# A change to a kernel

A Trainium2 kernel in raw Bass. Each change is traced through the code before it is run; then its result is given, and at the end why.

## The inputs

From the reference program:

~~~python
kernel_name = 'mk_flamingo_gated_d2_seqx_r8_5a30d8'
~~~

The reference program's inputs, by name, type and shape:

~~~text
x: float32 [4, 256, 256]
ctx_2048: float32 [4, 256, 256]
g_xattn: float32 [2]
g_ffn: float32 [2]
L0_xattn_Wq: float32 [256, 256]
L0_xattn_bq: float32 [256]
L0_xattn_Wkv: float32 [256, 512]
L0_xattn_bkv: float32 [512]
L0_xattn_Wp: float32 [256, 256]
L0_xattn_bp: float32 [256]
L0_ffn_router_weight: float32 [32, 256]
L0_ffn_e_bias: float32 [32]
L0_ffn_Wg: float32 [32, 176, 256]
L0_ffn_Wu: float32 [32, 176, 256]
L0_ffn_Wd: float32 [32, 256, 176]
L0_ffn_sWg: float32 [352, 256]
L0_ffn_sWu: float32 [352, 256]
L0_ffn_sWd: float32 [256, 352]
L1_ffn_gate_w: float32 [256, 32]
L1_ffn_wg: float32 [32, 256, 96]
L1_ffn_wu: float32 [32, 256, 96]
L1_ffn_wd: float32 [32, 96, 256]
L1_ffn_sg: float32 [256, 192]
L1_ffn_su: float32 [256, 192]
L1_ffn_sd: float32 [192, 256]
~~~

## The kernel

This version passes the check below. Parts that the changes do not touch are left out, as marked.

~~~python
from contextlib import ExitStack
import concourse.bass as bass
from concourse import mybir
F32 = mybir.dt.float32
F32R = mybir.dt.float32r
F16 = mybir.dt.float16
BF16 = mybir.dt.bfloat16
I32 = mybir.dt.int32
U32 = mybir.dt.uint32
ALU = mybir.AluOpType
ACT = mybir.ActivationFunctionType
AX = mybir.AxisListType
P = 128
T = 1024
NT = T // P
D = 256
# ... lines 17 to 34 left out
HEADS1, HD1 = 8, 32
SCALE1 = HD1 ** -0.5
PER_TILE = P // HD1
PAIRS1 = NT * PER_TILE // 2
A1_RING = 4
EXPERTS = 32
# ... lines 41 to 47 left out
EPS = 1e-5
XS_RING, Y_RING, Y2_RING, IDX = 8, 4, 4, 4
class Chain:
    def __init__(self, engine, done):
        self.engine, self.done, self.count = engine, done, 0
# ... lines 53 to 56 left out
def build(nc, a):
    ctx = ExitStack()
    with ctx:
        def sb(name, shape, dt=F32, stack=ctx):
            return stack.enter_context(nc.sbuf_tensor(name, shape, dt))
        def sem(name):
            return ctx.enter_context(nc.semaphore(name))
        psum = ctx.enter_context(nc.psum_tensor("psum", [P, 8, BANK], F32))
        def bank(b, n=1):
            return psum[:, b:b + n, :].rearrange("p b n -> p (b n)")
# ... lines 67 to 70 left out
        xn = xaug[:, :, 0:D]
# ... lines 72 to 83 left out
        tgate = sb("tgate", [P, 4])
        ident = sb("ident", [P, P])
# ... lines 86 to 93 left out
        a1pT = (oT[:, :, :].rearrange("p k t -> p (k t)").rearrange("p (j k m) -> p j k m", j=PER_TILE, k=2),
                osb_v[:, :].rearrange("p (j k m) -> p j k m", j=PER_TILE, k=2))
        stats = sb("stats", [P, NT, 6])
        mv = sb("mv", [P, NT, 2])
        rstd = sb("rstd", [P, NT])
        shift = sb("shift", [P, NT])
        half = sb("half", [P, NT])
# ... lines 101 to 133 left out
        both = sb("both", [P, IDX, 2, EXPERTS])
# ... lines 135 to 142 left out
        before = sb("before", [P, P])
        ones = sb("ones", [P, P])
# ... lines 145 to 153 left out
        at = {"k": 0, "q": 0}
# ... lines 155 to 164 left out
        with ExitStack() as prep:
# ... lines 166 to 177 left out
            inv = sb("inv", [P, NT * HEADS0], F32, prep)
# ... lines 179 to 184 left out
        W = sb("W", [P, 44 * 2 * D])
# ... lines 186 to 188 left out
        ybuf = sb("ybuf", [P, Y_RING, D])
        xTs = sb("xTs", [P, 2, KD, P])
        sg = sb("sg", [P, 2, 176])
        h = sb("h", [P, 2, 176])
        hT = sb("hT", [P, 2, D])
# ... lines 194 to 203 stand in the diff
        def mm3(pe, out, l_hi, l_lo, r_hi, r_lo, start=True, stop=True, **kw):
# ... lines 205 to 225 stand in the diff
            "dve", "pool", "ident", "wkv_hi", "wkv_lo", "wq_hi", "wq_lo", "ctx_hi", "ctx_lo", "stats",
            "rstd", "xn", "k_ps", "k_sb", "v_ps", "v_sb", "x_ps", "x_hi", "x_lo", "q_ps", "q_sb",
            "hat", "high", "rest", "mid", "low", "rows", "st_ps", "st_a", "st_d", "v_inv", "vi", "gate", "vt_ps", "v16", "zeros")}
        padded = [sem(f"padded{i}") for i in range(2)]
        FIRST_ACT, FIRST_DVE = 9, 12
        STACK_ON_ACT = [i < FIRST_ACT or i >= FIRST_DVE and i % 5 in (0, 2) for i in range(2 * HEADS0)]
        def stack_copied(i):
            mine = STACK_ON_ACT[i]
            return c1["st_a" if mine else "st_d"], sum(1 for v in STACK_ON_ACT[:i + 1] if v == mine)
# ... lines 235 to 244 left out
        with nc.Block() as block:
            @block.sync
            def _(sp):
# ... lines 248 to 262 left out
                for layer in range(2):
                    sp.dma_start(xs_dram[layer].rearrange("(e s) n -> s e n", s=SEG)[0:P],
                                 zeros[:, :].unsqueeze(1).to_broadcast([P, EXPERTS, ROW])).then_inc(padded[layer], 16)
            @block.gpsimd
            def _(pool):
# ... lines 268 to 273 left out
                pool.tensor_copy(ident16[:, :], ident[:, :]).then_inc(c1["ident"], 1)
                pool.tensor_copy(identb[:, :], ident[:, :]).then_inc(c1["ident"], 1)
# ... lines 276 to 291 left out
                pool.wait_ge(c1["xn"], NT)
# ... lines 293 to 309 left out
            def _(act):
                act.dma_start(wkv_raw, a["Wkv"].rearrange("(k p) n -> p k n", p=P)).then_inc(ld["wkv"], 16)
                act.wait_ge(c1["ident"], 1)
                act.activation(warm[:, :], half[:, :], ACT.Copy)
                act.wait_ge(ld["wkv"], 16)
                act.activation(wkv_hi[:, :, :], wkv_raw, ACT.Copy).then_inc(c1["wkv_hi"], 1)
                act.wait_ge(ld["ctxT"], 32)
                for k in range(KD):
                    act.activation(actT_hi[:, k, :], ctxT[:, k, :], ACT.Copy).then_inc(c1["ctx_hi"], 1)
                act.wait_ge(ld["wq"], 16)
                act.activation(wq_hi[:, :, :], wq_raw, ACT.Copy).then_inc(c1["wq_hi"], 1)
# ... lines 321 to 323 left out
                act.activation(tgate[:, :], gates[:, :], ACT.Tanh).then_inc(c1["gate"], 1)
                act.wait_ge(ld["b"], 80)
                for c in range(KD):
                    for n in range(NH):
                        u = c * NH + n
                        act.wait_ge(c1["v_ps"], u + 1)
                        act.activation(vT[:, c, n * BANK:(n + 1) * BANK], bank(2 + u % 2), ACT.Identity,
                                       bias=bv_c[:, c:c + 1]).then_inc(c1["v_sb"], 1)
                for k in range(KD):
                    for n in range(NH):
                        u = k * NH + n
                        act.wait_ge(c1["x_ps"], u + 1)
                        act.activation(actT_hi[:, k, n * BANK:(n + 1) * BANK], bank(4 + u),
                                       ACT.Copy).then_inc(c1["x_hi"], 1)
                act.wait_ge(c1["hat"], 1)
                act.activation(k_rows[:, :, 0, :], tokh, ACT.Copy).then_inc(c1["high"], 1)
                act.wait_ge(c1["rest"], 1)
                act.activation(k_rows[:, :, 1, :], tokh2, ACT.Copy).then_inc(c1["mid"], 1)
                def stacks(first, last):
                    for i in range(first, last):
                        if STACK_ON_ACT[i]:
                            act.wait_ge(c1["st_ps"], i + 1)
                            stack_out(lambda o, p_: act.activation(o, p_, ACT.Copy), i).then_inc(c1["st_a"], 1)
                stacks(0, FIRST_ACT)
                act.wait_ge(c1["hat"], 2)
                act.activation(q_rows[:, :, 0, :], tokh, ACT.Copy).then_inc(c1["high"], 1)
                act.wait_ge(c1["rest"], 2)
                act.activation(q_rows[:, :, 3, :], tokh2, ACT.Copy).then_inc(c1["mid"], 1)
# ... lines 352 to 435 left out
            def _(pe):
# ... lines 437 to 461 left out
                pe.wait_ge(c1["ident"], 2)
                pe.wait_ge(c1["xn"], NT)
# ... lines 464 to 506 left out
        SHARED = (3, 2)
# ... lines 508 to 511 left out
        for layer in range(2):
# ... lines 513 to 541 left out
        UNIT = [slice(2 * u, 2 * u + 2) for u in range(NT // 2)]
# ... lines 543 to 556 left out
        c2 = {n: sem("c2_" + n) for n in ("max", "scores", "exp", "p16", "out_ps", "rden", "osb")}
        pT_in = [sem(f"c2_pT_in{i}") for i in range(PT_RING)]
        cn = [{n: sem(f"cn{i}_" + n) for n in ("stats", "rstd", "xn")} for i in range(3)]
        chain = {n: sem("chain_" + n) for n in ("dve", "pool")}
        cp = {n: sem("cp_" + n) for n in (
            "o_ps", "o_sb", "y_ps", "x", "x_ps", "x_sb", "route_ps", "route_sb", "mask", "rank_ps", "ranked", "placed",
            "rep", "rep_ps", "tab")}
        scattered = [sem(f"scattered{i}") for i in range(2)]
        cw = {n: sem("cw_" + n) for n in ("shared", "gu0", "gu1", "down1")}
# ... lines 566 to 582 stand in the diff
            return slice(2 * u * P, (2 * u + 2) * P)
        def tile_cols(t):
            return slice(t * P, (t + 1) * P)
        with nc.Block() as block:
            @block.sync
            def _(sp):
                def turn(s):
                    sp.wait_ge(c2["p16"], s + 1)
                    if s >= PT_RING:
                        sp.wait_ge(c2["out_ps"], s - PT_RING + 1)
                    sp.dma_start_transpose(pT[:, s % PT_RING, :, :], p16[:, s % P_RING, :]).then_inc(pT_in[s % PT_RING], 16)
                def tiles_in(layer, first, n, done):
                    src = wffn[layer][SHARED[layer] + first:SHARED[layer] + first + n, :, 0:2 * D]
                    at = slice(first * 2 * D, (first + n) * 2 * D)
                    sp.dma_start(W[:, at].rearrange("p (j n) -> p j n", j=n), src.rearrange("j p n -> p j n")).then_inc(done, 16)
# ... lines 598 to 600 left out
                def table_of(layer, b):
                    n = min(IDX, BLOCKS[layer] - b)
                    _, rows = nc.values_load_multi_w_load_instructions(
                        tab[0:1, 0, b:b + n], engines=(mybir.EngineType.SP,), min_val=0, max_val=EXPERTS * SEG - P)
                    if layer == 1:
                        return [(r, None) for r in rows]
                    _, experts = nc.values_load_multi_w_load_instructions(
                        tab[0:1, 1, b:b + n], engines=(mybir.EngineType.SP,), min_val=0, max_val=EXPERTS - 1)
                    return list(zip(rows, experts))
                def block_in(layer, b, row, expert):
                    slot = b % XS_RING
# ... lines 612 to 614 left out
                    sp.dma_start(xs[:, slot, :], xs_dram[layer][bass.DynSlice(row, P), :]).then_inc(xs_in[slot], 16)
                    if layer == 0:
                        if b >= XS_RING:
                            sp.wait_ge(cf["down"], unit_of_block(b - XS_RING) + 1)
                        rows = wffn[0][SHARED[0]:, :, 2 * D:].rearrange("j (e c s) n -> j e c s n", e=EXPERTS, s=2)
                        for half in range(2):
                            sp.dma_start(dn[slot][half * TILES[0]:(half + 1) * TILES[0], :, :],
                                         rows[:, bass.DynSlice(expert, 1), :, half, :].rearrange("j e c n -> j (e c) n")
# ... lines 623 to 639 stand in the diff
                shared_in(0)
                loaded = 0
                for s in range(STEPS):
                    turn(s)
                    if s in (70, 86):
                        sp.wait_ge(c2["scores"], STEPS // 2)
                        tiles_in(0, 16 + (s - 70) // 4, 4, cw["gu0"])
                        loaded += 1
                sp.wait_ge(c2["scores"], STEPS)
                for first in (0, 4, 8, 12, 24, 28, 32, 36, 40):
                    if first == 32:
                        sp.wait_ge(c2["out_ps"], STEPS)
# ... lines 652 to 662 left out
                sp.wait_ge(cx["pT_ps"], 2 * PAIRS1)
                sp.wait_ge(cf["sum"], NT)
                down1 = wffn[1][SHARED[1]:, :, 2 * D:].rearrange("j (e r) n -> j r e n", r=ROWS)
                for r in range(ROWS):
                    sp.dma_start(dn1[r * TILES[1]:(r + 1) * TILES[1], :, :], down1[:, r, :, :]).then_inc(cw["down1"], 16)
                blocks_in(1)
                layer_out(1)
# ... lines 670 to 680 stand in the diff
            @block.tensor
            def _(pe):
                def scores(s):
                    t, head = step_at(s)
                    if s >= S_RING:
                        pe.wait_ge(c2["exp"], s - S_RING + 1)
# ... lines 687 to 689 left out
                    last.then_inc(c2["scores"], 1)
                def attend(s):
# ... lines 692 to 700 left out
                    last.then_inc(c2["out_ps"], 1)
                def o_transposed(u):
                    pe.wait_ge(c2["osb"], 2 * u + 2)
                    if u == NT // 2 - 1:
                        pe.wait_ge(c2["exp"], STEPS)
# ... lines 706 to 721 left out
                def x_transposed(layer, u):
                    pe.wait_ge(cn[2 * layer]["xn"], 2 * u + 2)
                    if layer == 1:
                        pe.wait_ge(cp["ranked"], turn_no(1, u) - 1)
                    ps = bank(post_bank(layer, u))
                    for k in range(KD):
                        for i in range(2):
                            last = pe.transpose(ps[:, k * D + i * P:k * D + (i + 1) * P], xn[:, 2 * u + i, k * P:(k + 1) * P],
                                                ident[:, :])
                    last.then_inc(cp["x_ps"], 1)
                def route(layer, u):
                    pe.wait_ge(cp["x_sb"], turn_no(layer, u))
                    ps = bank(post_bank(layer, u))
                    for i in range(2):
                        for k in range(KD):
                            last = pe.matmul(ps[:, i * EXPERTS:(i + 1) * EXPERTS], xT[:, k, tile_cols(2 * u + i)],
                                             rw[:, layer, k, :], start=k == 0, stop=k == KD - 1)
                    last.then_inc(cp["route_ps"], 1)
                def rank(layer, u):
                    pe.wait_ge(cp["mask"], turn_no(layer, u))
                    first, second = mask[:, 2 * u, :], mask[:, 2 * u + 1, :]
                    one, two, total = [bank(post_bank(layer, u))[:, i * EXPERTS:(i + 1) * EXPERTS] for i in range(3)]
# ... lines 744 to 747 left out
                    pe.matmul(total, ones[:, :], second, start=False, stop=True).then_inc(cp["rank_ps"], 1)
                def spread(layer):
                    pe.wait_ge(cp["rep"], layer + 1)
                    if layer == 1:
                        pe.wait_ge(cx["pT_a"], PAIRS1)
# ... lines 753 to 756 left out
                def x_block_transposed(q):
                    layer, _, b, _ = units[q]
                    n = block_no(q)
                    slot = b % XS_RING
                    pe.wait_ge(xs_in[slot], 16 * ring_turn(layer, b, XS_RING))
# ... lines 762 to 841 left out
                def scores1(n):
                    t = n // 2
                    pe.wait_ge(ld["ctok"], 16)
                    pe.wait_ge(cn[1]["xn"], t + 1)
                    if n >= 2:
                        pe.wait_ge(cx["exp"], n - 1)
# ... lines 848 to 853 left out
                    last.then_inc(cx["scores"], 1)
                def turn1(n, u):
                    if u == 0:
                        pe.wait_ge(cx["exp"], n + 1)
                        pe.wait_ge(cx["pT_d"], n)
                    else:
                        pe.wait_ge(cx["pT_a"], n)
                    for k in range(2):
                        for m in range(2):
                            last = pe.transpose(bank(6 + u)[:, k * D + m * P:k * D + (m + 1) * P],
                                                a1p[:, n % A1_RING, u, m, k * P:(k + 1) * P], ident[:, :])
                    last.then_inc(cx["pT_ps"], 1)
                def attend1(t):
                    pe.wait_ge(cx["pT_a"], 2 * t + 2)
                    pe.wait_ge(cx["pT_d"], 2 * t + 2)
                    if t >= 1:
                        pe.wait_ge(cx["out"], t)
                    for k in range(2):
                        for j in range(PER_TILE):
                            at = slice(j * HD1, (j + 1) * HD1)
# ... lines 874 to 883 stand in the diff
                    scores(s)
                for s in range(STEPS + LAG):
                    if s + S_RING < STEPS:
                        scores(s + S_RING)
                    w, at = divmod(s, 2 * HEADS0)
                    if 1 <= w <= 3:
# ... lines 890 to 893 left out
                        elif at == 11:
                            x_transposed(0, w - 1)
                        elif at == 13:
                            route(0, w - 1)
                        elif at == 23:
                            rank(0, w - 1)
                    if s >= LAG:
# ... lines 901 to 929 stand in the diff
                for i in range(LAST[1] - FIRST[1] + 2):
                    if i == 4:
                        spread(1)
                    ffn(1, i)
            @block.scalar
            def _(act):
                def exp(s):
# ... lines 937 to 940 left out
                    act.activation(e[:, s % 2, :], bank(s_bank(s), 2), ACT.Exp, bias=nmax[:, s % S_RING:s % S_RING + 1],
                                   accum_out=esum[:, t, head:head + 1]).then_inc(c2["exp"], 1)
# ... lines 943 to 948 left out
                def x_out(layer, u):
                    act.wait_ge(cp["x_ps"], turn_no(layer, u))
                    act.activation(xT[:, :, pair_cols(u)], bank(post_bank(layer, u)).rearrange("p (k n) -> p k n", k=KD),
                                   ACT.Copy).then_inc(cp["x_sb"], 1)
                def route_out(layer, u):
                    act.wait_ge(cp["route_ps"], turn_no(layer, u))
                    act.wait_ge(cp["placed"], turn_no(layer, u) - 1)
                    act.activation(score[:, :, :], bank(post_bank(layer, u))[:, 0:2 * EXPERTS].rearrange("p (t e) -> p t e", t=2),
                                   ACT.Tanh, scale=0.5).then_inc(cp["route_sb"], 1)
                def x_block_out(q):
# ... lines 959 to 962 left out
                    act.activation(xTs[:, n % 2, :, :], bank((7, 0)[n % 2])[:, 0:D].rearrange("p (k n) -> p k n", k=KD),
                                   ACT.Copy).then_inc(cf["xT_sb"], 1)
# ... lines 965 to 970 left out
                def y_block_out(q):
# ... lines 972 to 977 left out
                    act.activation(ybuf[:, b % Y_RING, :], bank(5 + item(q) % 2)[:, 0:D], ACT.Copy,
                                   scale=dot[:, b % XS_RING, 1:2]).then_inc(cf["y_sb"], 1)
# ... lines 980 to 985 left out
                        silu(q)
                    if first <= q - 2 < end and routed(q - 2):
                        y_block_out(q - 2)
                def exp1(n):
# ... lines 990 to 1001 stand in the diff
                    if t >= 2:
                        act.wait_ge(cx["out_ps"], t - 1)
                    act.activation(a1pT[t % 2][:, n % 2 * 2 + 1, :, :], bank(7).rearrange("p (k m) -> p k m", k=2),
                                   ACT.Copy).then_inc(cx["pT_a"], 1)
                for s in range(STEPS):
                    exp(s)
                    w, at = divmod(s, 2 * HEADS0)
                    if 1 <= w <= 3:
                        if at == 7:
                            o_out(w - 1)
                        elif at == 11:
                            norm_apply(act, 2 * w - 2, w - 1, cn[0]["rstd"], cn[0]["xn"])
                        elif at == 13:
                            x_out(0, w - 1)
                        elif at == 15:
# ... lines 1017 to 1042 stand in the diff
                    ffn(1, i)
            @block.vector
            def _(dve):
                step = Chain(dve, chain["dve"])
                def row_max(s):
                    dve.wait_ge(c2["scores"], s + 1)
                    if s >= S_RING:
                        dve.wait_ge(c2["exp"], s - S_RING + 1)
                    dve.tensor_reduce(nmax[:, s % S_RING:s % S_RING + 1], bank(s_bank(s), 2), AX.X,
                                      ALU.max, negate=True).then_inc(c2["max"], 1)
                def inverse_sum(t):
                    dve.wait_ge(c2["exp"], (t + 1) * HEADS0)
                    dve.reciprocal(rden[:, t, :], esum[:, t, :]).then_inc(c2["rden"], 1)
                def heads(v):
                    return v.rearrange("p (h d) -> p h d", h=HEADS0)
                def tile_out(t):
                    dve.wait_ge(c2["out_ps"], (t + 1) * HEADS0)
                    dve.wait_ge(c2["rden"], t + 1)
                    dve.tensor_tensor(heads(osb[:, t % TH, :]), heads(bank(0)[:, 0:D]),
                                      rden[:, t, :].unsqueeze(2).to_broadcast([P, HEADS0, HD0]), ALU.mult).then_inc(c2["osb"], 1)
                def post_x(u):
                    two = slice(2 * u, 2 * u + 2)
                    dve.wait_ge(cp["y_ps"], u + 1)
                    dve.scalar_tensor_tensor(x[:, two, :], bank(post_bank(0, u)).rearrange("p (t n) -> p t n", t=2), tgate[:, 0:1],
                                             x[:, two, :], ALU.mult, ALU.add).then_inc(cp["x"], 1)
# ... lines 1068 to 1079 left out
                def choose0(part, u):
# ... lines 1081 to 1105 left out
                    elif part == 5:
                        pick_marked(chosen, top8, sfc, 2)
                        dve.tensor_tensor(mask[:, UNIT[u], :], sf, ch, ALU.not_equal).then_inc(cp["mask"], 1)
                def choose1(u):
                    dve.wait_ge(cp["route_sb"], turn_no(1, u))
                    sc = masked[:, :, 0:EXPERTS]
                    if u == 0:
                        dve.memset(masked[:, :, EXPERTS:EXPERTS + 2], BIG)
                    step(dve.tensor_scalar(sc, score[:, :, :], 0.5, 0.5, ALU.mult, ALU.add))
                    pick_first(masked, top8, 2)
                    pick_marked(masked, top8, mout, 2)
                    dve.tensor_tensor(mask[:, UNIT[u], :], mout[:, :, 0:EXPERTS], sc, ALU.not_equal).then_inc(cp["mask"], 1)
                def place(part, layer, u):
                    k = TOP[layer]
                    here = UNIT[u]
                    flat = "p t e -> p (t e)"
                    if part == 0:
                        dve.wait_ge(cp["mask"], turn_no(layer, u))
                        dve.tensor_tensor_scan(kx[:, :, :].rearrange(flat), restart[:, :, :].rearrange(flat),
                                               mask[:, here, :].rearrange(flat), 0.0, ALU.mult, ALU.add)
                        sc = masked[:, :, 0:EXPERTS] if layer else score[:, :, :]
                        step(dve.tensor_tensor(wgt[:, :, :], mask[:, here, :], sc, ALU.mult))
                        dve.tensor_tensor(xaug[:, here, D:D + EXPERTS], kx[:, :, :],
                                          token_row[:, layer, here].unsqueeze(2).to_broadcast([P, 2, EXPERTS]), ALU.add)
                        step(dve.tensor_reduce(den[:, :], wgt[:, :, :], AX.X, ALU.add))
                    elif part == 1:
                        step(dve.tensor_scalar(den[:, :], den[:, :], 1e-20, None, ALU.add))
                        step(dve.reciprocal(den[:, :], den[:, :]))
                        step(dve.tensor_scalar(den[:, :], den[:, :], tgate[:, 2 + layer:3 + layer], GATE_SCALE[layer],
                                               ALU.mult, ALU.mult))
                        dve.tensor_tensor(xaug[:, here, D + EXPERTS:], wgt[:, :, :],
                                          den[:, :].unsqueeze(2).to_broadcast([P, 2, EXPERTS]), ALU.mult)
                    elif part == 2:
                        dve.wait_ge(cp["rank_ps"], turn_no(layer, u))
                        ps = bank(post_bank(layer, u))
                        step(dve.scalar_tensor_tensor(pos[:, :, :], ps[:, 0:2 * EXPERTS].rearrange("p (t e) -> p t e", t=2), 1.0,
                                                      over_tokens(base[:, u % 2, :], 2), ALU.add, ALU.add))
                        dve.tensor_tensor(base[:, 1 - u % 2, :], base[:, u % 2, :], ps[:, 2 * EXPERTS:3 * EXPERTS],
                                          ALU.add).then_inc(cp["ranked"], 1)
                        step(dve.tensor_tensor(pos[:, :, :], pos[:, :, :], mask[:, here, :], ALU.mult))
                    else:
                        pick_first(pos, posf, 2)
                        dve.tensor_scalar(posi[:, here, 0:k], posf[:, :, 0:k], 1.0, None, ALU.subtract).then_inc(cp["placed"], 1)
                def tables(part, layer):
                    nb = BLOCKS[layer]
                    if part == 0:
# ... lines 1152 to 1160 left out
                        dve.scalar_tensor_tensor(junk[:, 0, :], endb[:, :], row_no[:, :], nblk[:, :], ALU.is_le, ALU.mult,
                                                 accum_out=before_it)
                        step(dve.scalar_tensor_tensor(junk[:, 1, :], endb[:, :], row_no[:, :], ones[:, 0:EXPERTS], ALU.is_le,
                                                      ALU.mult, accum_out=expert))
                        dve.scalar_tensor_tensor(junk[:, 2, :], expert_no[:, :], expert, count[:, :], ALU.is_equal, ALU.mult,
                                                 accum_out=own_count)
# ... lines 1167 to 1174 left out
                        dve.tensor_copy(rep[:, :, :], bv[:, 8:12].unsqueeze(2).to_broadcast([P, 4, P])).then_inc(cp["rep"], 1)
                    else:
# ... lines 1177 to 1185 left out
                        dve.scalar_tensor_tensor(filled[:, 0:nb], ps[:, 2 * P:2 * P + nb], row_no[:, :], low[:, 0:nb],
                                                 ALU.is_gt, ALU.mult).then_inc(cp["tab"], 1)
                        dve.wait_ge(cp["tab"], layer + 1)
                def hidden(q):
# ... lines 1190 to 1196 left out
                    if routed(q):
                        by_tile = "p (j r) -> p j r"
                        dve.tensor_tensor(to.rearrange("p (r j) -> p j r", r=ROWS), s_.rearrange(by_tile, r=ROWS),
                                          u_.rearrange(by_tile, r=ROWS), ALU.mult).then_inc(cf["h"], 1)
                    else:
                        dve.tensor_tensor(to, s_, u_, ALU.mult).then_inc(cf["h"], 1)
# ... lines 1203 to 1230 left out
                def shared_out(q):
                    layer, _, t, _ = units[q]
                    dve.wait_ge(cf["down"], q + 1)
                    dve.scalar_tensor_tensor(x[:, t, :], bank(5 + item(q) % 2)[:, 0:D], tgate[:, 2 + layer:3 + layer], x[:, t, :],
                                             ALU.mult, ALU.add).then_inc(cf["x_sh"], 1)
                def ffn(layer, i):
# ... lines 1237 to 1244 left out
                    if q < end and routed(q):
                        b = units[q][2]
                        if b == 0:
                            for part in range(3):
                                goes_to(layer, 0, part)
                        if b % IDX and b - b % IDX + IDX < BLOCKS[layer]:
                            goes_to(layer, b - b % IDX + IDX, b % IDX - 1)
                def pooled(layer, t):
# ... lines 1253 to 1259 stand in the diff
                    else:
                        dve.wait_ge(*y2_landed(layer, t))
                        step(dve.tensor_tensor(y[:, 0:n], y[:, 0:n], y[:, n:2 * n], ALU.add))
                    if layer == 1:
                        step(dve.tensor_tensor(y[:, D:2 * D], y[:, D:2 * D], y[:, 2 * D:3 * D], ALU.add))
                    elif not pooled(layer, t):
# ... lines 1266 to 1280 stand in the diff
                    if t >= 2:
# ... lines 1282 to 1293 stand in the diff
                for s in range(STEPS):
                    row_max(s)
                    t, at = divmod(s, HEADS0)
                    if t and at == 2:
                        inverse_sum(t - 1)
                    elif t and at == 6:
                        tile_out(t - 1)
                    w, at = divmod(s, 2 * HEADS0)
                    if 1 <= w <= 3:
# ... lines 1303 to 1305 left out
                            choose0(at - 17, w - 1)
                        elif 23 <= at < 25:
                            place(at - 23, 0, w - 1)
                        elif 27 <= at < 29:
                            place(at - 25, 0, w - 1)
# ... lines 1311 to 1355 stand in the diff
                    elif i == 5:
                        tables(1, 1)
                    ffn(1, i)
                for t in range(NT):
                    routed_sum(1, t)
            @block.gpsimd
            def _(pool):
                step = Chain(pool, chain["pool"])
                def quantize(s):
                    pool.wait_ge(c2["exp"], s + 1)
                    if s >= P_RING:
                        pool.wait_ge(*pT_landed(s - P_RING))
                    pool.tensor_scalar(p16[:, s % P_RING, :], e[:, s % 2, :], PMAX, LIFT, ALU.mult,
                                       ALU.add).then_inc(c2["p16"], 1)
                def scatter(layer, i):
# ... lines 1371 to 1375 left out
                    if i % per == 0:
                        pool.wait_ge(cp["placed"], turn_no(layer, u))
                        pool.wait_ge(cn[2 * layer]["xn"], 2 * u + 2)
# ... lines 1379 to 1381 left out
                def y_scatter(layer, b):
                    n = layer * BLOCKS[0] + b
                    pool.wait_ge(cf["y_sb"], n + 1)
                    pool.wait_ge(cf["idx"], n + 1)
                    slot = b % XS_RING
                    pool.indirect_dma_start(
                        y_dram[layer][:, :], bass.IndirectOffsetOnAxis(idxi[:, slot:slot + 1], 0), ybuf[:, b % Y_RING, :],
# ... lines 1389 to 1395 stand in the diff
                    else:
                        step(pool.tensor_tensor(y[:, 0:n], y[:, 0:n], y[:, n:2 * n], ALU.add))
                        n //= 2
                        pool.tensor_tensor(y[:, 0:n], y[:, 0:n], y[:, n:2 * n], ALU.add).then_inc(cf["half"], 1)
                sent = 0
                for s in range(STEPS):
                    quantize(s)
                    w, at = divmod(s, 2 * HEADS0)
                    if 1 <= w <= 3 and at == 9:
                        norm_rstd(pool, step, 2 * w - 2, w - 1, cn[0]["stats"], cn[0]["rstd"])
# ... lines 1406 to 1409 left out
                    scatter(0, sent)
                    sent += 1
                norm_rstd(pool, step, 6, 3, cn[0]["stats"], cn[0]["rstd"])
                while sent < NT * TOP[0]:
                    scatter(0, sent)
# ... lines 1415 to 1437 stand in the diff
                    half_sum(1, t)
def _columns(w):
    import numpy as np
    n = w.shape[1] // P
# ... lines 1442 to 1487 left out
~~~

## The check

Each version is built for the chip and then run in the instruction-level simulator with its race detector on. The run must end, and the outputs must be finite and agree with the reference within bounds. A version can fail by a data race, a semaphore race, a deadlock, NaN or inf, wrong values, a read of memory that it has not written, or a refusal by the build. The simulator fills memory that was never written with NaN and refuses most reads of bytes that still belong to an earlier tile. The race detector takes semaphore waits and drains, with what follows from them, as order. Queue order serves between TensorE's matmuls and transposes, except in the row-tile case below; on another engine it does not order a compute instruction's write after an earlier compute instruction's read, whatever the distance. It also counts as data races, when nothing orders them, two engines on one PSUM bank and 32-partition quadrant, reads included; two matmuls from different row tiles of one tiling mode into one bank and quadrant; and two Pool instructions in which different Q7 cores both read or both write the same 16 partitions, the cores being counted from each operand's start partition. A wait on an engine's compute instruction covers its earlier compute instructions. Most reads of SBUF or PSUM bytes last written under another tensor's name are refused, padding included.

## Change 1, to the kernel above

~~~diff
--- before.py
+++ after.py
@@ -194,10 +194,14 @@
         Wv = [W[:, 0:n * 2 * D].rearrange("p (j k g e r) -> p k g j e r", j=n, k=KD, g=2, e=EXPERTS) for n in (44, 24)]
         dn1 = W[0:96, 24 * 2 * D:24 * 2 * D + EXPERTS * D].rearrange("p (e n) -> p e n", e=EXPERTS)
         y2 = [W[:, (32 + 4 * i) * 2 * D:(36 + 4 * i) * 2 * D] for i in range(Y2_RING - 1)]
+        y2_last = [W[:, 3 * i * 2 * D:3 * (i + 1) * 2 * D] for i in range(NT)]
         y2.append(xs[:, :, :].rearrange("p s n -> p (s n)")[:, 0:8 * D])
         a1p = W[:, 24 * 2 * D:32 * 2 * D].rearrange("p (r u m n) -> p r u m n", r=A1_RING, u=2, m=2)
         a1nb = sb("a1nb", [P, A1_RING, 4])
+        a1sum = sb("a1sum", [P, A1_RING, 4])
+        a1rs = sb("a1rs", [P, A1_RING, 4])
         inv1 = sb("inv1", [P, D])
+        out1 = sb("out1", [P, D])
         rep = sb("rep", [P, 4, P])
         sw = sb("sw", [P, 3, 3 * D])
         ld = {n: sem("ld_" + n) for n in ("x", "ctxT", "ctok", "wkv", "wq", "wp", "rw", "b", "g")}
@@ -205,21 +209,23 @@
             pe.matmul(out, l_hi, r_hi, start=start, stop=False, **kw)
             pe.matmul(out, l_hi, r_lo, start=False, stop=False, **kw)
             return pe.matmul(out, l_lo, r_hi, start=False, stop=stop, **kw)
-        def norm_stats(dve, step, t, done):
-            dve.bn_stats(stats[:, t, :], x[:, t, :])
-            step(dve.bn_stats(stats[:, t + 1, :], x[:, t + 1, :]))
-            dve.bn_aggr(mv[:, t, :], stats[:, t, :])
-            dve.bn_aggr(mv[:, t + 1, :], stats[:, t + 1, :]).then_inc(done, 1)
-        def norm_rstd(pool, step, t, n, stats_ready, done, spread=1.0):
-            two = slice(t, t + 2)
-            pool.wait_ge(stats_ready, n + 1)
-            pool.tensor_scalar(shift[:, two], mv[:, two, 0], -1.0, None, ALU.mult)
-            step(pool.tensor_scalar(rstd[:, two], mv[:, two, 1], spread, spread * EPS, ALU.mult, ALU.add))
-            step(pool.tensor_tensor(rstd[:, two], rstd[:, two], half[:, two], ALU.pow))
-            pool.tensor_tensor(shift[:, two], shift[:, two], rstd[:, two], ALU.mult).then_inc(done, 1)
-        def norm_apply(act, t, n, rstd_ready, done):
-            act.wait_ge(rstd_ready, n + 1)
-            for i in (t, t + 1):
+        def norm_stats(dve, step, t, done, n=2):
+            for i in range(t, t + n):
+                last = dve.bn_stats(stats[:, i, :], x[:, i, :])
+            step(last)
+            for i in range(t, t + n):
+                last = dve.bn_aggr(mv[:, i, :], stats[:, i, :])
+            last.then_inc(done, 1)
+        def norm_rstd(pool, step, t, turn, stats_ready, done, spread=1.0, n=2):
+            at = slice(t, t + n)
+            pool.wait_ge(stats_ready, turn + 1)
+            pool.tensor_scalar(shift[:, at], mv[:, at, 0], -1.0, None, ALU.mult)
+            step(pool.tensor_scalar(rstd[:, at], mv[:, at, 1], spread, spread * EPS, ALU.mult, ALU.add))
+            step(pool.tensor_tensor(rstd[:, at], rstd[:, at], half[:, at], ALU.pow))
+            pool.tensor_tensor(shift[:, at], shift[:, at], rstd[:, at], ALU.mult).then_inc(done, 1)
+        def norm_apply(act, t, turn, rstd_ready, done, n=2):
+            act.wait_ge(rstd_ready, turn + 1)
+            for i in range(t, t + n):
                 act.activation(xn[:, i, :], x[:, i, :], ACT.Identity, bias=shift[:, i:i + 1],
                                scale=rstd[:, i:i + 1]).then_inc(done, 1)
         c1 = {n: sem("c1_" + n) for n in (
@@ -566,17 +572,18 @@
         xs_in = [sem(f"xs_in{i}") for i in range(XS_RING)]
         dn_in = [sem(f"dn_in{i}") for i in range(XS_RING)]
         y_out = [sem(f"y_out{i}") for i in range(Y_RING)]
-        y_in = [sem(f"y_in{i}") for i in range(Y2_RING)]
+        y_in = [sem(f"y_in{i}") for i in range(NT)]
         cf = {n: sem("cf_" + n) for n in (
             "xT_ps", "xT_sb", "g_ps", "s", "h", "hT_ps", "hT_sb", "down", "y_ps", "y_sb", "x_sh", "idx", "half", "sum")}
         cx = {n: sem("cx_" + n) for n in (
-            "scores", "bias", "exp", "pT_ps", "pT_a", "pT_d", "out_ps", "out", "x")}
+            "scores", "bias", "exp", "rs", "pT_ps", "pT_a", "pT_d", "out_ps", "inv", "out", "x")}
         stored = sem("stored")
         def pT_landed(s):
             return pT_in[s % PT_RING], 16 * (s // PT_RING + 1)
         def y2_landed(layer, t):
-            slot = t % Y2_RING
-            return y_in[slot], 16 * (t // Y2_RING + 1 + layer * len(range(slot, NT, Y2_RING)))
+            return y_in[t], 16 * (layer + 1)
+        def rows_of(layer, t):
+            return y2_last[t] if layer else y2[t % Y2_RING]
         def all_scattered(layer, slot):
             return 16 * (len(range(slot, BLOCKS[0], Y_RING)) + layer * len(range(slot, BLOCKS[1], Y_RING)))
         def pair_cols(u):
@@ -623,17 +630,18 @@
                                          ).then_inc(dn_in[slot], 16)
                 def blocks_in(layer):
                     sp.wait_ge(cp["tab"], layer + 1)
+                    table = table_of(layer, 0)
                     sp.wait_ge(scattered[layer], 16 * NT * TOP[layer])
                     for b in range(BLOCKS[layer]):
-                        if b % IDX == 0:
+                        if b and b % IDX == 0:
                             table = table_of(layer, b)
                         block_in(layer, b, *table[b % IDX])
                 def sums_in(layer, t):
                     k = TOP[layer]
-                    if layer or t >= Y2_RING:
-                        sp.wait_ge(cf["sum"], layer * NT + max(0, t - Y2_RING + 1))
+                    if layer == 0 and t >= Y2_RING:
+                        sp.wait_ge(cf["sum"], t - Y2_RING + 1)
                     src = y_dram[layer][t * P * k:(t + 1) * P * k, :].rearrange("(p k) d -> p (k d)", k=k)
-                    sp.dma_start(y2[t % Y2_RING][:, 0:k * D], src).then_inc(y_in[t % Y2_RING], 16)
+                    sp.dma_start(rows_of(layer, t)[:, 0:k * D], src).then_inc(y_in[t], 16)
                 def layer_out(layer):
                     for slot in range(Y_RING):
                         sp.wait_ge(y_out[slot], all_scattered(layer, slot))
@@ -670,11 +678,7 @@
                 o = a["out"].rearrange("(n p) d -> p n d", p=P)
                 for t in range(NT):
                     sums_in(1, t)
-                    if t >= Y2_RING and t % 2 == 1:
-                        u = (t - Y2_RING) // 2
-                        sp.wait_ge(cf["sum"], NT + 2 * u + 2)
-                        sp.dma_start(o[:, UNIT[u], :], x[:, UNIT[u], :]).then_inc(stored, 16)
-                for u in range(2, NT // 2):
+                for u in range(NT // 2):
                     sp.wait_ge(cf["sum"], NT + 2 * u + 2)
                     sp.dma_start(o[:, UNIT[u], :], x[:, UNIT[u], :]).then_inc(stored, 16)
                 sp.wait_ge(stored, 16 * (NT // 2))
@@ -874,10 +878,14 @@
                             last = pe.matmul(bank(0)[at, 0:D],
                                              ctxT[:, k, t * P + j * HD1:t * P + (j + 1) * HD1],
                                              a1pT[t % 2][:, j, k, :], start=k == 0, stop=k == 1, skip_group_check=True)
-                    for k in range(2):
+                    pe.wait_ge(cx["rs"], 2 * t + 2)
+                    for m in range(2):
                         for j in range(PER_TILE):
-                            last = pe.matmul(bank(0)[j * HD1:(j + 1) * HD1, D:2 * D], ones[:, 0:HD1],
-                                             a1pT[t % 2][:, j, k, :], start=k == 0, stop=k == 1, skip_group_check=True)
+                            at = j % 2 * 2 + m
+                            inverse = a1rs[:, (2 * t + j // 2) % A1_RING, at:at + 1]
+                            last = pe.matmul(bank(0)[j * HD1:(j + 1) * HD1, D + m * P:D + (m + 1) * P],
+                                             inverse.to_broadcast([P, HD1]), ident[:, :], start=True, stop=True,
+                                             skip_group_check=True)
                     last.then_inc(cx["out_ps"], 1)
                 of_block = {}
                 for s in range(S_RING):
@@ -901,29 +909,29 @@
                         attend(s - LAG)
                 o_transposed(3)
                 for i in range(LAST[0] - FIRST[0] + 2):
-                    if i == 2:
+                    if i == 1:
                         project(3)
+                    elif i == 4:
+                        x_transposed(0, 3)
+                    elif i == 5:
+                        route(0, 3)
                     elif i == 6:
-                        x_transposed(0, 3)
-                    elif i == 8:
-                        route(0, 3)
-                    elif i == 11:
                         rank(0, 3)
-                    elif i == 15:
+                    elif i == 9:
                         spread(0)
                     ffn(0, i)
-                for i in range(2 * NT + 9):
-                    u, at = divmod(i - 10, 4)
+                for i in range(2 * NT + 7):
+                    u, at = divmod(i - 8, 4)
                     if i < 2 * NT:
                         scores1(i)
-                    if at == 0 and 0 <= u < NT // 2:
-                        x_transposed(1, u)
                     if 2 <= i < 2 * NT + 2:
                         turn1(i - 2, 0)
                         turn1(i - 2, 1)
                     if 4 <= i < 2 * NT + 4 and i % 2 == 0:
                         attend1((i - 4) // 2)
                     if at == 0 and 0 <= u < NT // 2:
+                        x_transposed(1, u)
+                    elif at == 1 and 0 <= u < NT // 2:
                         route(1, u)
                     elif at == 2 and 0 <= u < NT // 2:
                         rank(1, u)
@@ -990,12 +998,17 @@
                     act.wait_ge(cx["bias"], n + 1)
                     if n >= A1_RING:
                         act.wait_ge(cx["pT_ps"], 2 * (n - A1_RING) + 2)
+                        act.wait_ge(cx["rs"], n - A1_RING + 1)
                     for u in range(2):
                         for m in range(2):
                             at = 2 * u + m
                             last = act.activation(a1p[:, n % A1_RING, u, m, :], bank(2 + 2 * (n % 2) + u)[:, m * D:(m + 1) * D],
-                                                  ACT.Exp, bias=a1nb[:, n % A1_RING, at:at + 1])
+                                                  ACT.Exp, bias=a1nb[:, n % A1_RING, at:at + 1],
+                                                  accum_out=a1sum[:, n % A1_RING, at:at + 1])
                     last.then_inc(cx["exp"], 1)
+                def inverse_out1(t):
+                    act.wait_ge(cx["out_ps"], t + 1)
+                    act.activation(inv1[:, :], bank(0)[:, D:2 * D], ACT.Copy, scale=tgate[:, 1:2]).then_inc(cx["inv"], 1)
                 def turned1(n):
                     t = n // 2
                     act.wait_ge(cx["pT_ps"], 2 * n + 2)
@@ -1017,26 +1030,29 @@
                             route_out(0, w - 1)
                 o_out(3)
                 for i in range(LAST[0] - FIRST[0] + 2):
-                    if i == 5:
+                    if i == 3:
                         norm_apply(act, 6, 3, cn[0]["rstd"], cn[0]["xn"])
-                    elif i == 6:
+                    elif i == 4:
                         x_out(0, 3)
-                    elif i == 8:
+                    elif i == 5:
                         route_out(0, 3)
                     ffn(0, i)
-                norm_apply(act, 0, 0, cn[1]["rstd"], cn[1]["xn"])
-                for i in range(2 * NT + 8):
-                    u, at = divmod(i - 9, 4)
+                norm_apply(act, 0, 0, cn[1]["rstd"], cn[1]["xn"], 1)
+                norm_apply(act, 1, 1, cn[1]["rstd"], cn[1]["xn"], 1)
+                for i in range(2 * NT + 6):
+                    u, at = divmod(i - 8, 4)
                     if at == 0 and 0 <= u < NT // 2:
                         norm_apply(act, 2 * u, u, cn[2]["rstd"], cn[2]["xn"])
                     elif at == 1 and 0 <= u < NT // 2:
                         x_out(1, u)
-                    elif at == 2 and 0 <= u < NT // 2:
-                        route_out(1, u)
                     if i < 2 * NT and i % 4 == 3 and i // 4 < 3:
-                        norm_apply(act, 2 * (i // 4) + 2, i // 4 + 1, cn[1]["rstd"], cn[1]["xn"])
+                        norm_apply(act, 2 * (i // 4) + 2, i // 4 + 2, cn[1]["rstd"], cn[1]["xn"])
+                    if 5 <= i < 2 * NT + 5 and i % 2 == 1:
+                        inverse_out1((i - 5) // 2)
                     if i < 2 * NT:
                         exp1(i)
+                    if at == 1 and 0 <= u < NT // 2:
+                        route_out(1, u)
                     if 2 <= i < 2 * NT + 2:
                         turned1(i - 2)
                 for i in range(LAST[1] - FIRST[1] + 2):
@@ -1253,7 +1269,7 @@
                     return t >= 2 if layer == 0 else t % 2 == 1
                 def routed_sum(layer, t):
                     n = TOP[layer] // 2 * D
-                    y = y2[t % Y2_RING]
+                    y = rows_of(layer, t)
                     dve.wait_ge(cf["x_sh"], NT * (layer + 1))
                     if pooled(layer, t):
                         dve.wait_ge(cf["half"], sum(1 for i in range(layer * NT + t + 1) if pooled(i // NT, i % NT)))
@@ -1266,15 +1282,20 @@
                         step(dve.tensor_tensor(y[:, 0:2 * D], y[:, 0:2 * D], y[:, 2 * D:4 * D], ALU.add))
                     step(dve.tensor_tensor(acc[:, t % 2, :], y[:, 0:D], y[:, D:2 * D], ALU.add))
                     dve.tensor_tensor(x[:, t, :], x[:, t, :], acc[:, t % 2, :], ALU.add).then_inc(cf["sum"], 1)
-                def sums_normed(u):
-                    dve.wait_ge(cf["sum"], 2 * u + 2)
-                    norm_stats(dve, step, 2 * u, cn[1]["stats"])
+                def sums_normed(t, n):
+                    dve.wait_ge(cf["sum"], t + n)
+                    norm_stats(dve, step, t, cn[1]["stats"], n)
                 def row_max1(n):
                     dve.wait_ge(cx["scores"], n + 1)
                     if n >= A1_RING:
                         dve.wait_ge(cx["exp"], n - A1_RING + 1)
                     dve.tensor_reduce(a1nb[:, n % A1_RING, :], bank(2 + 2 * (n % 2), 2).rearrange("p (m n) -> p m n", n=D), AX.X,
                                       ALU.max, negate=True).then_inc(cx["bias"], 1)
+                def inverse_sum1(n):
+                    dve.wait_ge(cx["exp"], n + 1)
+                    if n >= A1_RING:
+                        dve.wait_ge(cx["out_ps"], (n - A1_RING) // 2 + 1)
+                    dve.reciprocal(a1rs[:, n % A1_RING, :], a1sum[:, n % A1_RING, :]).then_inc(cx["rs"], 1)
                 def turned1(n):
                     t = n // 2
                     dve.wait_ge(cx["pT_ps"], 2 * n + 1)
@@ -1282,12 +1303,10 @@
                         dve.wait_ge(cx["out_ps"], t - 1)
                     dve.tensor_copy(a1pT[t % 2][:, n % 2 * 2, :, :], bank(6).rearrange("p (k m) -> p k m", k=2)).then_inc(cx["pT_d"], 1)
                 def tile_out1(t):
-                    dve.wait_ge(cx["out_ps"], t + 1)
-                    step(dve.reciprocal(inv1[:, :], bank(0)[:, D:2 * D]))
-                    dve.scalar_tensor_tensor(inv1[:, :], bank(0)[:, 0:D], tgate[:, 1:2], inv1[:, :], ALU.mult,
-                                             ALU.mult).then_inc(cx["out"], 1)
+                    dve.wait_ge(cx["inv"], t + 1)
+                    dve.tensor_tensor(out1[:, :], bank(0)[:, 0:D], inv1[:, :], ALU.mult).then_inc(cx["out"], 1)
                     dve.wait_ge(cx["out"], t + 1)
-                    dve.tensor_tensor(x[:, t, :], x[:, t, :], inv1[:, :], ALU.add).then_inc(cx["x"], 1)
+                    dve.tensor_tensor(x[:, t, :], x[:, t, :], out1[:, :], ALU.add).then_inc(cx["x"], 1)
                     if t % 2 == 1:
                         dve.wait_ge(cx["x"], t + 1)
                         norm_stats(dve, step, t - 1, cn[2]["stats"])
@@ -1311,45 +1330,46 @@
                 inverse_sum(NT - 1)
                 tile_out(NT - 1)
                 for i in range(LAST[0] - FIRST[0] + 2):
-                    if i == 3:
+                    if i == 1:
                         post_x(3)
-                    elif i == 9:
+                    elif i == 5:
                         for part in range(6):
                             choose0(part, 3)
                         place(0, 0, 3)
-                    elif i == 10:
                         place(1, 0, 3)
-                    elif i == 11:
+                    elif i == 6:
                         place(2, 0, 3)
                         place(3, 0, 3)
-                    elif i == 12:
+                    elif i == 7:
                         tables(0, 0)
-                    elif i == 16:
+                    elif i == 10:
                         tables(1, 0)
                     ffn(0, i)
-                routed_sum(0, 0)
-                routed_sum(0, 1)
-                sums_normed(0)
-                for i in range(2 * NT + 10):
-                    u, at = divmod(i - 11, 4)
+                for t in range(2):
+                    routed_sum(0, t)
+                    sums_normed(t, 1)
+                for i in range(2 * NT + 8):
+                    u, at = divmod(i - 10, 4)
+                    if at == 0 and 0 <= u < NT // 2:
+                        choose1(u)
+                    elif at == 1 and 0 <= u < NT // 2:
+                        place(2, 1, u)
+                        place(3, 1, u)
                     if i < 2 * NT:
                         row_max1(i)
+                    if 1 <= i <= 2 * NT:
+                        inverse_sum1(i - 1)
+                    if 5 <= i < 2 * NT + 5 and i % 2 == 1:
+                        tile_out1((i - 5) // 2)
                     if 2 <= i < 2 * NT + 2:
                         turned1(i - 2)
-                    if 5 <= i < 2 * NT + 5 and i % 2 == 1:
-                        tile_out1((i - 5) // 2)
                     if i < 12 and i % 4 < 2:
                         routed_sum(0, i // 4 * 2 + 2 + i % 4)
                         if i % 4 == 1:
-                            sums_normed(i // 4 + 1)
+                            sums_normed(i // 4 * 2 + 2, 2)
                     if at == 0 and 0 <= u < NT // 2:
-                        choose1(u)
-                    elif at == 1 and 0 <= u < NT // 2:
                         place(0, 1, u)
                         place(1, 1, u)
-                    elif at == 2 and 0 <= u < NT // 2:
-                        place(2, 1, u)
-                        place(3, 1, u)
                 for i in range(LAST[1] - FIRST[1] + 2):
                     if i == 1:
                         tables(0, 1)
@@ -1389,7 +1409,7 @@
                         None).then_inc(y_out[b % Y_RING], 16)
                 def half_sum(layer, t):
                     n = TOP[layer] // 2 * D
-                    y = y2[t % Y2_RING]
+                    y = rows_of(layer, t)
                     pool.wait_ge(*y2_landed(layer, t))
                     if layer == 1:
                         pool.tensor_tensor(y[:, 0:n], y[:, 0:n], y[:, n:2 * n], ALU.add).then_inc(cf["half"], 1)
@@ -1415,23 +1435,27 @@
                     sent += 1
                 for b in range(BLOCKS[0]):
                     y_scatter(0, b)
-                norm_rstd(pool, step, 0, 0, cn[1]["stats"], cn[1]["rstd"], 1.0 / SCALE1 ** 2)
-                half_sum(0, 2)
-                half_sum(0, 3)
-                for u in range(1, NT // 2):
-                    if u == NT // 2 - 1:
-                        norm_rstd(pool, step, 0, 0, cn[2]["stats"], cn[2]["rstd"])
-                    norm_rstd(pool, step, 2 * u, u, cn[1]["stats"], cn[1]["rstd"], 1.0 / SCALE1 ** 2)
-                    if u < NT // 2 - 1:
-                        half_sum(0, 2 * u + 2)
-                        half_sum(0, 2 * u + 3)
-                norm_rstd(pool, step, 2, 1, cn[2]["stats"], cn[2]["rstd"])
+                def rstd1(t, n, turn):
+                    norm_rstd(pool, step, t, turn, cn[1]["stats"], cn[1]["rstd"], 1.0 / SCALE1 ** 2, n)
+                def rstd2(u):
+                    norm_rstd(pool, step, 2 * u, u, cn[2]["stats"], cn[2]["rstd"])
+                rstd1(0, 1, 0)
+                rstd1(1, 1, 1)
+                for t in range(2, 5):
+                    half_sum(0, t)
+                rstd1(2, 2, 2)
+                for t in range(5, NT):
+                    half_sum(0, t)
+                rstd1(4, 2, 3)
+                rstd2(0)
+                rstd1(6, 2, 4)
+                rstd2(1)
                 for i in range(NT * TOP[1]):
                     scatter(1, i)
-                    if i == 5:
-                        norm_rstd(pool, step, 4, 2, cn[2]["stats"], cn[2]["rstd"])
-                    elif i == 15:
-                        norm_rstd(pool, step, 6, 3, cn[2]["stats"], cn[2]["rstd"])
+                    if i == 10:
+                        rstd2(2)
+                    elif i == 17:
+                        rstd2(3)
                 for b in range(BLOCKS[1]):
                     y_scatter(1, b)
                 for t in range(1, NT, 2):
~~~

### Trace

1. Hunks in order.
- a. New view `y2_last[i]` = `W` tiles 3i..3i+2. New tensors `a1sum`, `a1rs`, `out1`.
- b. `norm_stats`, `norm_rstd`, `norm_apply` take a count `n`.
- c. `y_in` grows to NT semaphores. `cx` gains `rs` and `inv`. New `y2_landed` and `rows_of`.
- d. `table_of(layer, 0)` moves before the `scattered` wait. `sums_in` waits on `cf["sum"]` for layer 0 only.
- e. Output stores move after all `sums_in(1, t)`.
- f. `attend1` replaces the ones-matmul by matmuls of broadcast `a1rs` against `ident`, into bank 0 columns D..2D.
- g. PE schedule shifted.
- h. `exp1` gains `accum_out=a1sum` and an `rs` wait. New `inverse_out1` on ACT reads bank 0.
- i. ACT schedule shifted.
- j. DVE: `rows_of`, `sums_normed(t, n)`, `inverse_sum1`, new `tile_out1`, schedule shifted.
- k. Pool: `rows_of`, reordered `rstd1`, `rstd2`, `half_sum`.

2. Counts on `cn[1]`. DVE stats increments: tile 0 gives 1, tile 1 gives 2, tiles 2-3 give 3 (i=1), 4-5 give 4 (i=5), 6-7 give 5 (i=9). Pool turns 0..4 wait for 1..5. ACT turns are 0, 1, then `i // 4 + 2` = 2, 3, 4 at i=3, 7, 11. `xn` still counts one per tile. The counts agree.

3. `y_in`. Each `y_in[t]` gets one DMA per layer, with waits at 16 and then 32. The layer-1 DMA follows `sp.wait_ge(cf["sum"], NT)`, which follows the layer-0 waits.

4. `y2_last`. It spans `W` tiles 0..23, matching the 24 of `Wv[1]`. Each slot is 6D wide; the `routed_sum` layer-1 slices imply n = 3D, so TOP[1] = 6 and the row fits. Can the DMA overwrite weights PE still reads? `layer_out(1)` waits on all `y_out`, which follow `y_sb` and so the down matmuls of routed blocks. PE order covers earlier gate matmuls. Whether shared units precede routed ones is in lines left out. `dn1` starts at tile 24, disjoint.

5. Bank 0, ACT against DVE. `inverse_out1(t)` waits `out_ps >= t+1`. `tile_out1(t)` waits `inv >= t+1` before reading bank 0. `attend1(t+1)` waits `out >= t+1`, so it follows both reads. `inverse_out1(t+1)` rewrites `inv1` after `out_ps >= t+2`, which follows `out >= t+1`. That chain closes the bank conflict and the `inv1` reuse.

6. PSUM flags. The Trainium skill, page "PSUM — Partial Sum Buffer", says a first matmul clears the bank's bits on its quadrant but not the data. The k=0/k=1 groups have finished before the single `start=True, stop=True` matmuls, so their sums stay. `out_ps` rides the last matmul.

7. Values of the new matmul. out[c, n] = sum over p of a1rs[p]·ident[p, n] = a1rs[n], for n in chunk m. Quadrant j of tile t uses pair n = 2t + j//2 and u = j%2, so `at = 2u + m` matches `exp1`. The old sum ran over the same keys. `tgate[:, 1:2]` moves into the ACT scale. The operand is SBUF fp32 with a zero step; the Trainium skill does not say whether a stationary operand may have one, so a refusal stays possible.

8. `a1sum` and `a1rs` rings. `exp1(n)` waits `rs >= n-3` before rewriting slot n%4. `inverse_sum1(n)` waits `exp >= n+1` and `out_ps >= (n-4)//2+1`; slot n-4 is read by `attend1((n-4)//2)`. For n=4 that is `out_ps >= 1`, for n=15 `out_ps >= 6`. Both hazards are ordered. All four columns are written before the reciprocal.

9. `out1`. Within one trip: the mult writes `out1` and increments `out`, DVE waits `out >= t+1`, the add reads `out1` and increments `x`. Does anything order the next trip's write after that read? For odd t, `dve.wait_ge(cx["x"], t + 1)` does. For even t no such line stands in `tile_out1`, and DVE queue order does not order a write after a read. The old code had the same shape on `inv1`, so the cover must come from later waits; it is traced for t=0.

10. t=0 runs at DVE i=5, t=1 at i=7. A wait on any later DVE compute instruction covers the add. In i=5, `turned1(3)`, `routed_sum(0, 5)` with `step` calls, and `sums_normed(4, 2)` waiting on `cf["sum"] >= 6` follow the add. That DVE increment comes after the add, so the pair is ordered.

11. t=2 at i=9: `routed_sum(0, 7)` and `sums_normed(6, 2)` follow, ordered likewise. t=4 at i=13, t=5 at i=15: i=14 has u=1, at=0, so `choose1(1)` runs `step`, and `place(0, 1, 1)` waits on `cp["mask"]`, a DVE increment. Ordered. t=6 at i=17: i=18 has u=2, at=0, the same cover. The `out1` suspicion closes on every even trip.

12. Deadlock, first trips. DVE i=0: `row_max1(0)`, then `routed_sum(0, 2)` needs half 1. Pool gives it after `rstd1(1,1,1)`, which needs stats 2, already given. `half_sum(0,4)` needs slot 0 free (sum >= 1), given. `half_sum(0,5..7)` need sum >= 2, 3, 4, given by DVE i=1. `rstd1(2,2,2)` needs stats 3 from i=1. `rstd1(4,..)` needs i=5, `rstd2(0)` needs `tile_out1(1)` at i=7, `rstd1(6,..)` needs i=9. ACT needs turn 3 at i=7, `rstd2(0)` at i=8, turn 4 at i=11. None points backwards.

13. Middle trips. PE i=8: `attend1(2)` needs `pT_d >= 6` (DVE i=7), `out >= 2` (i=7), `rs >= 6` (i=6), `pT_a >= 6` (ACT i=7). `x_transposed(1,0)` needs ACT i=8. ACT i=9: `x_out`, `inverse_out1(2)`, `exp1(9)`, `route_out(1,0)` needs PE i=9 `route`. PE i=9 first runs `scores1(9)` and `turn1(7)`, needing `pT_d >= 7` (DVE i=8) and `pT_a >= 7` (ACT i=8). DVE i=10 `choose1(0)` needs ACT i=9. PE i=10 `rank` follows `attend1(3)`, needing `out >= 3` and `pT_d >= 8` from DVE i=9. No cycle.

14. `rstd2` placement. With 6 picks per tile, unit u covers scatters 12u..12u+11. `rstd2(2)` comes after scatter 10 (needs placed u=0, DVE i=11) and is wanted at ACT i=16. `rstd2(3)` comes after scatter 17 (placed u=1, DVE i=15), wanted at ACT i=20. Neither depends on its consumer. Ranges reach the last unit: PE i=22, ACT i=21, DVE i=23.

15. Route bank in layer 1. `post_bank` is in lines left out. `x_transposed(1,u)` now follows `attend1` and `turn1` in the same trip; whether it shares a bank with them cannot be read here. `xn` rewrite by `cn[2]` follows `x` of the tile, hence its scores.

16. `shift`/`rstd` rewrite by `rstd2(u)` after ACT's `cn[1]` reads: the stats follow `attend1`, `scores1` and the `cn[1]["xn"]` wait. Ordered.

17. The layer-0 tail shifts keep relative order per engine among themselves, but move to earlier trips of `ffn(0, i)`, whose bank use and waits are partly left out. `table_of` still follows the `cp["tab"]` wait.

18. No fault follows from the printed lines. The riskiest new access is ACT's read of bank 0 beside DVE's, closed by `dve.wait_ge(cx["inv"], t + 1)` and `pe.wait_ge(cx["out"], t)`. Residual risks are bank sharing in the shifted schedule and the zero-step operand. The forecast is a pass.

Verdict before the run: it passes the check (chance of passing: 62 in 100).

### Result

The version passed the check. It also gave the right result on a Trainium2 chip.

## Why change 1 passed

A near version was refused by the build:

~~~text
AssertionError: scalar_tensor_tensor: in0 and in1 cannot both be in PSUM; an instruction reads at most one non-scalar input from PSUM (copy one to SBUF first)
  line 1504, in kernel: build(nc, dram)
  line 1054, in build: @block.vector
  line 1358, in _: tile_out1((i - 5) // 2)
  line 1301, in tile_out1: dve.scalar_tensor_tensor(inv1[:, :], bank(0)[:, 0:D], tgate[:, 1:2], bank(0)[:, D:2 * D], ALU.mult,
~~~

From that version to this one:

~~~diff
--- before.py
+++ after.py
@@ -202,4 +202,5 @@
         a1rs = sb("a1rs", [P, A1_RING, 4])
         inv1 = sb("inv1", [P, D])
+        out1 = sb("out1", [P, D])
         rep = sb("rep", [P, 4, P])
         sw = sb("sw", [P, 3, 3 * D])
@@ -576,5 +577,5 @@
             "xT_ps", "xT_sb", "g_ps", "s", "h", "hT_ps", "hT_sb", "down", "y_ps", "y_sb", "x_sh", "idx", "half", "sum")}
         cx = {n: sem("cx_" + n) for n in (
-            "scores", "bias", "exp", "rs", "pT_ps", "pT_a", "pT_d", "out_ps", "out", "x")}
+            "scores", "bias", "exp", "rs", "pT_ps", "pT_a", "pT_d", "out_ps", "inv", "out", "x")}
         stored = sem("stored")
         def pT_landed(s):
@@ -1006,4 +1007,7 @@
                                                   accum_out=a1sum[:, n % A1_RING, at:at + 1])
                     last.then_inc(cx["exp"], 1)
+                def inverse_out1(t):
+                    act.wait_ge(cx["out_ps"], t + 1)
+                    act.activation(inv1[:, :], bank(0)[:, D:2 * D], ACT.Copy, scale=tgate[:, 1:2]).then_inc(cx["inv"], 1)
                 def turned1(n):
                     t = n // 2
@@ -1044,4 +1048,6 @@
                     if i < 2 * NT and i % 4 == 3 and i // 4 < 3:
                         norm_apply(act, 2 * (i // 4) + 2, i // 4 + 2, cn[1]["rstd"], cn[1]["xn"])
+                    if 5 <= i < 2 * NT + 5 and i % 2 == 1:
+                        inverse_out1((i - 5) // 2)
                     if i < 2 * NT:
                         exp1(i)
@@ -1298,9 +1304,8 @@
                     dve.tensor_copy(a1pT[t % 2][:, n % 2 * 2, :, :], bank(6).rearrange("p (k m) -> p k m", k=2)).then_inc(cx["pT_d"], 1)
                 def tile_out1(t):
-                    dve.wait_ge(cx["out_ps"], t + 1)
-                    dve.scalar_tensor_tensor(inv1[:, :], bank(0)[:, 0:D], tgate[:, 1:2], bank(0)[:, D:2 * D], ALU.mult,
-                                             ALU.mult).then_inc(cx["out"], 1)
+                    dve.wait_ge(cx["inv"], t + 1)
+                    dve.tensor_tensor(out1[:, :], bank(0)[:, 0:D], inv1[:, :], ALU.mult).then_inc(cx["out"], 1)
                     dve.wait_ge(cx["out"], t + 1)
-                    dve.tensor_tensor(x[:, t, :], x[:, t, :], inv1[:, :], ALU.add).then_inc(cx["x"], 1)
+                    dve.tensor_tensor(x[:, t, :], x[:, t, :], out1[:, :], ALU.add).then_inc(cx["x"], 1)
                     if t % 2 == 1:
                         dve.wait_ge(cx["x"], t + 1)
~~~

The most fragile place is `tile_out1`, since `attend1` now leaves both factors in PSUM: the output in `bank(0)[:, 0:D]` and the inverse sums in `bank(0)[:, D:2 * D]`. The near version gave both to one `scalar_tensor_tensor`, and the build refused it: "in0 and in1 cannot both be in PSUM". The rule comes from the message. The Trainium skill, page "PSUM — Partial Sum Buffer", agrees: a VectorE instruction takes at most one tensor input from PSUM, and given two, trn2 reads the second as zeros without an error.

This version has `inverse_out1` copy `bank(0)[:, D:2 * D]` into the SBUF tensor `inv1`, scaled by `tgate[:, 1:2]`. The DVE `tensor_tensor` into `out1` then has one PSUM input. The kernel before the change obeyed the rule too, because its `reciprocal` wrote `inv1` to SBUF first.

The copy puts a second reader on bank 0. `dve.wait_ge(cx["inv"], t + 1)` places DVE's read after ACT's, and ACT's `act.wait_ge(cx["out_ps"], t + 1)` carries the order after the matmuls. `pe.wait_ge(cx["out"], t)` holds the next tile's matmuls until both reads are done. Without the `inv` wait the two engines would likely meet on one bank and quadrant (not run).

The trace in hindsight. Step 5 decided it: the chain `out_ps`, `inv`, `out` orders ACT, DVE and PE on bank 0. The trace never checked that the new `tensor_tensor` has only one PSUM input, the rule that refused the near version.

The result settles the zero-step `inverse.to_broadcast([P, HD1])` operand of step 7: it built and was right on the chip. Steps 4, 15 and 17 rested on left-out lines: unit order, `post_bank`, and the waits in `ffn`. The pass shows no race there. TOP[1] = 6 in steps 4 and 14 was inferred from slices, and the cover in steps 10 and 11 leaned partly on the unprinted body of `step`.

To carry over. When a change moves a factor into PSUM beside a matmul output, count the PSUM tensor inputs of each VectorE instruction that combines them: only one is allowed. If another engine copies one out, check that a semaphore orders its read of the bank against VectorE's read and the next matmul.
